# A change to a kernel

A Trainium2 kernel in raw Bass. Each change is traced through the code before it is run; then its result is given, and at the end why.

## The inputs

The reference program's inputs, by name, type and shape:

~~~text
x: float32 [1, 512, 512]
ctx_1024: float32 [1, 8192, 512]
itok_BxS_0_4095: int32 [1, 512]
itok_BxS2_1_4095: int32 [1, 8192]
L0_xattn_W_q: float32 [512, 512]
L0_xattn_b_q: float32 [512]
L0_xattn_W_kv: float32 [512, 1024]
L0_xattn_b_kv: float32 [1024]
L0_xattn_W_o: float32 [512, 512]
L0_xattn_b_o: float32 [512]
L0_attn_w_qkv: float32 [512, 1536]
L0_attn_w_o: float32 [512, 512]
L0_attn_log_scale: float32 [16]
L0_ffn_router_w: float32 [32, 512]
L0_ffn_router_bias: float32 [32]
L0_ffn_gate_w: float32 [32, 128, 512]
L0_ffn_up_w: float32 [32, 128, 512]
L0_ffn_down_w: float32 [32, 512, 128]
L0_ffn_sgate_w: float32 [512, 512]
L0_ffn_sup_w: float32 [512, 512]
L0_ffn_sdown_w: float32 [512, 512]
~~~

## The kernel

This version passes the check below. Parts that the changes do not touch are left out, as marked.

~~~python
import math
from contextlib import ExitStack
import concourse.bass as bass
from concourse import mybir
F32 = mybir.dt.float32
F32R = mybir.dt.float32r
BF16 = mybir.dt.bfloat16
I32 = mybir.dt.int32
ALU = mybir.AluOpType
ACT = mybir.ActivationFunctionType
AX = mybir.AxisListType.X
T = 512
D = 512
NCH = 16
NE = 36
SCALE = 1.0 / math.sqrt(32.0)
EPS = 1e-5
MAGIC = 12582912.0
INV2PI = 0.15915494309189535
P2A = 6.28125
P2B = 0.0019353071795864769
PI_LOW = 3.1415925
HALF_PI = 1.5707963267948966
NEG = -1.0e30
HALVES = [(i + 16) % 32 for i in range(32)]
UNITS = [(c, u) for c in range(NCH - 2) for u in range(8)]
UNITS += [(NCH - 2 + v % 2, 4 * h + u) for h in range(2) for v in range(2) for u in range(4)]
UNIT = {cu: n for n, cu in enumerate(UNITS)}
SINES, COSINES, LAYER_NORM = 12, 24, 36
QUERY_LOW = 12 * 14
ROPE = {12 * 7 + 1: (0, 0), 12 * 7 + 2: (0, 1), 12 * 9: (0, 2), 12 * 10: (0, 3)}
ROTATE_Q = {12 * 8 + 1: 0, 12 * 8 + 2: 1, 12 * 9 + 1: 2, 12 * 10 + 1: 3}
KEY_HIGH = {12 * 8 + 4: (0, 0), 12 * 9 + 6: (0, 1), 12 * 11 + 4: (0, 2), 12 * 12 + 8: (0, 3)}
QUERY_HIGH = {12 * 8 + 7: 0, 12 * 9 + 9: 1, 12 * 11 + 7: 2, 12 * 12 + 11: 3}
Y_HIGH, Y_LOW, KEY_LOW, SCORES, MAXIMA = {}, {}, {}, {}, {}
def first_key(c):
    return 8 * c - (4 if c == NCH - 1 else 0)
# ... lines 38 to 48 left out
HALF_STEPS = 16 * NCH
def step_of(k):
    return k // 16, k % 16 // 4, k % 4 // 2, k % 2
KEYS_READY = {(c_, g_): slot_ + 6 for slot_, (c_, g_) in KEY_HIGH.items()}
slot_ = 12 * 15 - 5
for k_ in range(-1, HALF_STEPS):
# ... lines 55 to 57 left out
    if k_ == 16 * (NCH - 1) - 1:
        FIRST_KEYS = slot_ + 6
    if k_ >= 16 * (NCH - 1) and k_ % 4 == 3:
        MAXIMA[slot_ + 2] = k_ % 16 // 4
SECOND_KEYS = 12 * 8 * NCH + 2
UNIT_SLOTS = 12 * len(UNITS)
SLOTS = max(*SCORES, *MAXIMA, SECOND_KEYS) + 1
LAST_VALUES = min(s_ for s_ in SCORES if s_ >= UNIT_SLOTS)
EXP_TABLE, FIRST_STACK, ROWS_AT = 12 * 13 + 9, 12 * 24 + 7, 12 * 126 + 5
STEPS = 2 * 4 * 4 * NCH
VALUES, queue_, due_ = {}, [], 0
def on_pe(kt):
    return kt % 8 == 7
def pieces_of(z):
    kt = z % 64
    pieces = [(z, q, True) for q in ((None,) if kt in (0, 63) else range(2))]
    if on_pe(kt):
        pieces += [(z, q, False) for q in ((None,) if kt == 7 else range(2))]
    return pieces
def last_piece(piece):
    return piece == pieces_of(piece[0])[-1]
def value_tiles(pieces):
    return [z for z, q, own in pieces if own and q != 0]
for p_ in range(STEPS):
    VALUES[p_] = []
    if p_ % 2:
        queue_ += pieces_of(p_ // 2)
    if p_ % 3 == 2:
        due_ = min(due_ + 27, 34)
        while due_ >= 8 and len(queue_) > 3 + p_ % 2 and 2 * queue_[0][0] + 4 <= p_:
            VALUES[p_].append(queue_.pop(0))
            due_ -= 8 * (2 if VALUES[p_][-1][1] is None else 1)
VALUES_END = queue_
def sums_done(z):
    g, kt = z // 64, z % 64
    return 56 * g + kt - kt // 8 + (not on_pe(kt))
SLOTS_1 = 2048
PAIRS = 32
NXS = 4
NO = 4
BUFFERS = 13
SLOT = [n % BUFFERS for n in range(34)]
def transfers(n):
    return len(halves(n - 1)) if 16 < n < 33 else 2 if SLOT[n] == BUFFERS - 1 else 1
def landed(n):
    return sum(16 * transfers(k) for k in range(n + 1) if SLOT[k] == SLOT[n])
def experts(n):
    return 32 if n == 0 else 34 if n == 33 else 2 * (n - 1)
def halves(i):
    return range(2 if i < PAIRS - 1 else 1)
def build(nc, A, out):
    with ExitStack() as top:
        program(nc, A, out, top)
def program(nc, A, out, top):
    def sem(name):
        return top.enter_context(nc.semaphore(name))
    def stack():
        st = ExitStack()
        def sb(name, shape, dt=F32):
            return st.enter_context(nc.sbuf_tensor(name, shape, dt))
        return st, sb
    def load(queue, to, of):
        to, of = (a.bitcast(F32) if a.dtype == F32R else a for a in (to, of))
        return queue.dma_start(to, of)
    pe, act, dve, pool, sp = nc.tensor, nc.scalar, nc.vector, nc.gpsimd, nc.sync
    kscr = nc.dram_tensor("kscr", (4, NCH, 2, 128, 512), F32, kind="Internal").ap()
    vscr = nc.dram_tensor("vscr", (4, NCH, 128, 512), F32, kind="Internal").ap()
    cscr = nc.dram_tensor("cscr", (8, 2, 2, 16, 2, 512), F32, kind="Internal").ap()
    qscr = nc.dram_tensor("qscr", (4, 128, 4, 512), F32, kind="Internal").ap()
    xscr = nc.dram_tensor("xscr", (512, 512), F32, kind="Internal").ap()
    oscr = nc.dram_tensor("oscr", (2048, 512), F32, kind="Internal").ap()
    tscr = nc.dram_tensor("tscr", (2 * SLOTS_1, 1), I32, kind="Internal").ap()
    PS = top.enter_context(nc.psum_tensor("PS", [128, 8, 512], F32))
# ... lines 131 to 134 left out
    X = sbp("X", [128, 4, 512])
# ... lines 136 to 145 left out
    R = [sbr(f"R{i}", [128, 4, 512], F32R) for i in range(4)]
# ... lines 147 to 150 left out
    wide_2 = sbc("wide_2", [128, 5120])
# ... lines 152 to 162 left out
    first, sb1 = stack()
# ... lines 164 to 182 left out
    NB = 4 * NCH
# ... lines 184 to 204 left out
    def turned(c, g, step):
        return 4 * (4 * (c - 1) + g) + step
    def scored(k):
        return k + 2
    def last_b(c, g):
        return 16 * c + 4 * g + 3
    def free_keys(c):
        return UNIT[c, 7] + 1
    def values_of(c):
        return y if c == NCH - 2 else vo
    def unit_bank(n):
        return (6, 7, 4, 5)[n % 4] if n < 8 else 6 + n % 2
    def y_low_ready(engine, c):
        if c < 2:
            engine.wait_ge(yl_dve, c + 1)
        else:
            engine.wait_ge(yl_pool, c - 1)
    def split_product(o, lh, ll, rh, rl):
        for k in range(4):
            pe.matmul(o, lh(k), rh(k), start=k == 0, stop=False)
            pe.matmul(o, lh(k), rl(k), start=False, stop=False)
            last = pe.matmul(o, ll(k), rh(k), start=False, stop=k == 3)
        return last
# ... lines 228 to 241 left out
    def first_pe():
# ... lines 243 to 245 left out
        for i in range(3):
            pe.matmul(PS[:, i, :], cosv[0:9, 128 * (i // 2):128 * (i // 2) + 128],
                      posf[:, (i % 2) * 512:(i % 2) * 512 + 512], start=True, stop=True).then_inc(pos_spread, 1)
        for i in range(6):
            pe.matmul(PS[:, 7, 0:128], ident[:, :], ident[:, :], start=True, stop=True)
        for n, (c, u) in enumerate(UNITS):
# ... lines 252 to 276 left out
            for m in range(12):
# ... lines 278 to 289 left out
                if 12 * n + m == ROWS_AT:
                    pe.wait_ge(kv_taken, n)
                    maxima_rows(0)
        pe.wait_ge(kv_taken, len(UNITS) - 1)
        for slot in range(UNIT_SLOTS, SLOTS):
            first_scores(slot)
# ... lines 296 to 318 left out
    def maxima_rows(g):
        pe.wait_ge(nm_done, g + 1)
        if g:
            pe.wait_ge(row_done, g)
        for qt in range(4):
            last = pe.transpose(PS[0:4, 7, qt * 128:(qt + 1) * 128], nm[:, g:16:4, qt], ident[:, :])
        last.then_inc(rows_made, 1)
# ... lines 326 to 373 left out
    def take_values(n):
        c, u = UNITS[n]
        act.copy(values_of(c)[:, :, (u - 4) * 128:(u - 3) * 128],
                 PS[:, unit_bank(n), :].rearrange("p (g n) -> p g n", g=4)).then_inc(kv_taken, 1)
# ... lines 378 to 426 left out
    def act_rows(g):
        act.wait_ge(rows_made, g + 1)
        act.copy(nmT[32 * g:32 * g + 4, :], PS[0:4, 7, :]).then_inc(row_done, 1)
    def first_dve():
# ... lines 431 to 437 left out
        for g in range(4):
            cols = slice(g * 128, (g + 1) * 128)
            dve.wait_ge(w_high, g + 1)
            dve.tensor_tensor(Wl[:, :, cols], wk[:, :, cols], Wh[:, :, cols].bitcast(F32), ALU.subtract).then_inc(w_low, 1)
        dve.wait_ge(const_in, 32)
        for i in range(3):
            dve.wait_ge(pos_spread, i + 1)
            dve.tensor_scalar(ang[:, i * 512:(i + 1) * 512], PS[:, i, :], cst[:, 0:1], None, ALU.mult).then_inc(angles, 1)
        dve.wait_ge(angles, 3)
        dve.tensor_scalar(nn[:, :], ang[:, :], INV2PI, MAGIC, ALU.mult, ALU.add).then_inc(angles, 1)
        dve.wait_ge(angles, 4)
        dve.tensor_scalar(nn[:, :], nn[:, :], MAGIC, None, ALU.subtract).then_inc(angles, 1)
        dve.wait_ge(angles, 5)
        dve.scalar_tensor_tensor(ang[:, :], nn[:, :], -P2A, ang[:, :], ALU.mult, ALU.add).then_inc(angles, 1)
# ... lines 452 to 463 left out
        for n in range(len(UNITS)):
            if n == 7:
                for t in range(4):
                    cols = slice(t * 128, (t + 1) * 128)
                    dve.wait_ge(xT_high, t + 1)
                    dve.tensor_tensor(xl[:, :, cols], PS[:, t, :].rearrange("p (c n) -> p c n", c=4),
                                      xh[:, :, cols].bitcast(F32), ALU.subtract).then_inc(xT_low, 1)
            for m in range(12):
                first_dve_side(12 * n + m)
        for slot in range(UNIT_SLOTS, SLOTS):
            first_dve_side(slot)
    def first_dve_side(slot):
# ... lines 476 to 529 left out
        if slot in MAXIMA:
            g = MAXIMA[slot]
            dve.wait_ge(max_taken, last_b(NCH - 1, g) + 1)
            dve.tensor_reduce(nm[:, g:16:4, :], mpart[:, g:16:4, :, :], AX, ALU.max, negate=True).then_inc(nm_done, 1)
    def larger(k):
        c, g, qp, which = step_of(k)
        for j in range(2):
            for t in range(2):
                last = dve.tensor_tensor_reduce(
                    out=rel[k % 2][:, j, t, :], in0=PS[:, 2 * (k % 2) + j, 256 * t:256 * t + 256], in1=rel[k % 2][:, j, t, :],
                    scale=1.0, scalar=NEG, op0=ALU.add, op1=ALU.max,
                    accum_out=mpart[:, 4 * (2 * which + j) + g, 2 * qp + t, c:c + 1])
        return last
# ... lines 543 to 588 left out
    def load_y(c):
        load(sp, y[:, :, :], A["y"][c].rearrange("p (k n) -> p k n", k=4)).then_inc(y_in, 16)
    def load_cs(c):
        for r in range(0, 128, 32):
            load(sp, cs[c % 2][r:r + 32, :, :],
                 cscr[c // 2, c % 2].rearrange("s f t n -> (s f) t n")).then_inc(cs_in[c % 2], 16)
    def load_queries(g):
        for i, part in enumerate((0, 1, 0)):
            for j, to in enumerate((Wh, Wl)):
                load(sp, to[32 * i:32 * i + 32, :, :].rearrange("p a b -> p (a b)")
                     .rearrange("p (h g n) -> p h g n", h=2, g=4)[:, :, g, :],
                     qscr[part].rearrange("(j h p) g n -> p j h g n", j=2, h=2)[:, j, :, g, :]).then_inc(stack_in[g], 16)
    def load_rows(g):
        sp.wait_ge(row_done, g + 1)
        for j, to in enumerate((Wh, Wl)):
            load(sp, to[96:97, :, :].rearrange("p a b -> p (a b)")
                 .rearrange("p (h g n) -> p h g n", h=2, g=4)[:, :, g, :],
                 nmT[32 * g + 2 * j:32 * g + 2 * j + 2, :]).then_inc(stack_in[g], 16)
    def load_k(n):
        g, c, i = n // NCH, n % NCH, n % 3
        for row, part in ((0, 0), (32, 0), (64, 1)):
            load(sp, kp[i][row:row + 32, :, :],
                 kscr[g, c, part].rearrange("(h p) n -> p h n", h=4)).then_inc(k_in[i], 16)
    def load_v(n):
        load(sp, vt[n % 3], vscr[n // NCH, n % NCH].rearrange("p (j n) -> p j n", j=4)).then_inc(v_in[n % 3], 16)
# ... lines 614 to 692 left out
    P = [sb2(f"P{i}", [128, 4, 512]) for i in range(4)]
# ... lines 694 to 698 left out
    on = [sb2("on0", [128, 512]), o3]
    bo = sb2("bo", [128, 512])
    O, DEN = PS[:, 6, :], PS[:, 7, :]
# ... lines 702 to 708 left out
    def Qs(ix):
        if ix % 4 == 0:
            return first_stack[0:97, ix // 4, :]
        x_, o_ = (Wh, Wl)[ix // 8], ix % 8 * 512
        return x_[0:97, o_ // 1024, o_ % 1024:o_ % 1024 + 512]
    def scores_done(s):
        return 2 * s + 2
    def second_pe():
        pe.wait_ge(relued, HALF_STEPS)
        pe.wait_ge(consts, 1)
        for p in range(STEPS):
# ... lines 720 to 736 left out
            if p == 5:
                pe.wait_ge(kv_taken, len(UNITS))
            if p in (5, 7, 9):
                maxima_rows(p // 2 - 1)
# ... lines 741 to 750 left out
        cols = slice(0, 512) if q is None else slice(256 * q, 256 * q + 256)
# ... lines 752 to 770 left out
    def denominators(g):
        pe.wait_ge(summed, 56 * (g + 1))
        for i in range(2):
            for hd in range(4):
                ins = pe.matmul(PS[32 * hd:32 * hd + 32, 7, :], ones[:, :], acc[g % 2][i][:, hd, :],
                                start=False, stop=i == 1)
        ins.then_inc(den_made, 1)
# ... lines 778 to 806 left out
    def take_output(g):
        act.wait_ge(o_made, g + 1)
        if g > 1:
            act.wait_ge(oT_low, g - 1)
        act.copy(on[g % 2][:, :], O).then_inc(o_taken, 1)
    def split_output(g):
        act.wait_ge(o_scaled, 2 * g + 2)
        act.activation(R[0][:, g, :], on[g % 2][:, :], ACT.Identity, bias=cst[:, 16 + g:17 + g]).then_inc(oT_high, 1)
    def second_dve():
        dve.wait_ge(k_turned, turned(NCH - 1, 3, 4))
        for p in range(STEPS):
            if p % 2:
                add_up(p // 2)
            for z in value_tiles(VALUES[p]):
                if z >= 64 and z % 64 == 2:
                    scale_output(z // 64 - 1)
                if z >= 64 and z % 64 == 6:
                    low_output(z // 64 - 1)
# ... lines 825 to 842 left out
    def scale_output(g):
        o = on[g % 2]
        dve.wait_ge(den_made, g + 1)
        dve.reciprocal(rec[:, :], DEN).then_inc(o_scaled, 1)
        dve.wait_ge(o_scaled, 2 * g + 1)
        dve.wait_ge(o_taken, g + 1)
        dve.tensor_tensor(o[:, :], o[:, :], rec[:, :], ALU.mult).then_inc(o_scaled, 1)
    def low_output(g):
        dve.wait_ge(oT_high, g + 1)
        dve.scalar_tensor_tensor(R[1][:, g, :], on[g % 2][:, :], cst[:, 16 + g:17 + g], R[0][:, g, :].bitcast(F32),
                                 ALU.add, ALU.subtract).then_inc(oT_low, 1)
# ... lines 854 to 937 left out
    V2 = sbe("V2", [128, 4, 512])
# ... lines 939 to 954 left out
    PT = [sbq(f"PT{j}", [128, 4, 512 - 128 * j]) for j in range(4)]
# ... lines 956 to 970 left out
    w_lows, split3 = sem("w_lows"), sem("split3")
    pair_in = [sem(f"pair_in{i}") for i in range(BUFFERS)]
    slot_of = [first_pair[:, :], Wp[:, 0, :], Wp[:, 1, :], Wp[:, 2, :], wide[:, 9216:12288]]
    def load_pair(n):
        e = experts(n)
        load(sp, slot_of[SLOT[n]].rearrange("p (e n) -> p e n", e=2),
             A["w_e"][e:e + 2].rearrange("e p n -> p e n")).then_inc(pair_in[SLOT[n]], 16)
    ROWS = [slice(32 * hd, 32 * hd + 32) for hd in range(4)]
    TILES = (((3, 0),), ((2, 0),), ((1, 0), (0, 256)))
    def blocks(u, half):
        return [(qt, off, j) for qt, off in TILES[u % 3] for j in range(qt + 1)][2 * half:2 * half + 2]
    def turn_on_act(half, n):
        return half == 0 and n == 1
    SIDE, BY_ACT, BY_DVE, ON_ACT = {}, [], [], []
    def side_use(key, on_act):
        SIDE[key] = len(ON_ACT)
        ON_ACT.append(on_act)
        BY_ACT.append(sum(ON_ACT))
        BY_DVE.append(len(ON_ACT) - sum(ON_ACT))
    def side_turn(u, half):
        for n in range(len(blocks(u, half))):
            side_use(("turn", u, half, n), turn_on_act(half, n))
# ... lines 993 to 1010 left out
    def side_bank(k):
        return (1, 6, 0)[k % 3]
    def side_emptied(engine, k):
        if ON_ACT[k]:
            engine.wait_ge(side_act, BY_ACT[k])
        else:
            engine.wait_ge(side_dve, BY_DVE[k])
    def last_turn(u):
        return SIDE["turn", u, 1, len(blocks(u, 1)) - 1]
    def out_products(qt, o, parts, first, last):
        for k in parts:
            for i, (a_, b_) in enumerate(((0, 2), (0, 3), (1, 2))):
                ins = pe.matmul(o, R[a_][:, k, qt * 128:(qt + 1) * 128], R[b_][:, k, :],
                                start=first and k == parts[0] and i == 0, stop=last and k == parts[-1] and i == 2)
        return ins
    def keep_busy(n, x, spare):
        for _ in range(n):
            pe.matmul(PS[:, spare, :], x[:, 0, 0:128], x[:, 0, :], start=True, stop=True)
    def turn_input(nth, made):
        for t in range(4):
            pe.wait_ge(norms, 17 * nth + 14 + t)
            for c in range(4):
                ins = pe.transpose(PS[:, 4 + t, c * 128:(c + 1) * 128], xn2[:, t, c * 128:(c + 1) * 128], ident[:, :])
            ins.then_inc(made, 1)
    def third_pe():
# ... lines 1036 to 1040 left out
        for qt in range(3):
            out_products(qt, PS[:, qt, :], (3,), False, True).then_inc(outs, 1)
        out_products(3, PS[:, 3, :], (0, 1, 2, 3), True, True).then_inc(outs, 1)
        pe.wait_ge(early_high, 1)
        keep_busy(13, wh[0], 4)
# ... lines 1046 to 1070 left out
        pe.wait_ge(split3, 6)
        pe.wait_ge(w_lows, 16)
        pe.wait_ge(raised, 23)
        out_products(0, PS[:, 2, :], (0, 1, 2), True, False)
# ... lines 1075 to 1081 left out
        for qt in range(3):
            out_products(qt, PS[:, 2 + qt, :], (3,), False, True).then_inc(outs, 1)
        out_products(3, PS[:, 5, :], (0, 1, 2, 3), True, True).then_inc(outs, 1)
        keep_busy(13, R[3], 0)
        turn_input(1, xT2_made)
    def project(part, u):
        k_ = SIDE["project", part, u]
        if u == 0:
            pe.wait_ge(w_lows, 4 * part + 4)
        if k_ > 2:
            side_emptied(pe, k_ - 3)
        cols = slice(u * 128, (u + 1) * 128)
# ... lines 1094 to 1127 left out
    def turn_over(u, half):
        if half == 0:
            pe.wait_ge(raised, 2 * u + 2)
        for n, (qt, off, j) in enumerate(blocks(u, half)):
            k = SIDE["turn", u, half, n]
            side_emptied(pe, k - 3)
            for hd in range(4):
                ins = pe.transpose(PS[:, side_bank(k), 128 * hd:128 * hd + 128],
                                   P2[u % 3][:, hd, off + 128 * j:off + 128 * j + 128], ident[:, :])
            ins.then_inc(side_made, 1)
# ... lines 1138 to 1155 left out
    def split_high(made, high):
        for t in range(4):
            act.wait_ge(made, t + 1)
            act.copy(R[0][:, :, t * 128:(t + 1) * 128],
                     PS[:, 4 + t, :].rearrange("p (c n) -> p c n", c=4)).then_inc(high, 1)
# ... lines 1161 to 1210 left out
    def take_projection(part, u):
        k = SIDE["project", part, u]
        act.wait_ge(side_made, k + 1)
        if part == 0:
            act.mul(qk[0][:, u, :], PS[:, side_bank(k), :], SCALE).then_inc(side_act, 1)
        else:
            act.copy((qk[1] if part == 1 else V2)[:, u, :], PS[:, side_bank(k), :]).then_inc(side_act, 1)
    def raise_scores(u, hp):
        act.wait_ge(shifts, 2 * u + hp + 1)
        if u > 2 and hp == 0:
            act.wait_ge(side_made, last_turn(u - 3) + 1)
        for hd in (2 * hp, 2 * hp + 1):
            for qt, off in TILES[u % 3]:
                w = 128 * (qt + 1)
                c = 16 * (u // 3) + 4 * qt + hd
                ins = act.activation(P2[u % 3][:, hd, off:off + w], PS[:, 2 + hd, off:off + w], ACT.Exp,
                                     bias=nmx[:, c:c + 1], accum_out=den[:, c:c + 1])
        ins.then_inc(raised, 1)
    def turned_to(qt, j):
        return PT[j][:, :, 128 * (qt - j):128 * (qt - j) + 128]
    def take_turned(u):
        qt, off, j = blocks(u, 0)[1]
        k = SIDE["turn", u, 0, 1]
        act.wait_ge(side_made, k + 1)
        if u > 2:
            act.wait_ge(pv2_made, u // 3)
        act.copy(turned_to(qt, j), PS[:, side_bank(k), :].rearrange("p (h n) -> p h n", h=4)).then_inc(side_act, 1)
    def take_shares(g):
        k = SIDE["share", g]
        act.wait_ge(side_made, k + 1)
        if g > 1:
            act.wait_ge(at_done, g - 1)
        act.copy(rt[g % 2][:, :], PS[:, side_bank(k), :]).then_inc(side_act, 1)
# ... lines 1244 to 1257 left out
    def split_low(high, low):
        for t in range(4):
            cols = slice(t * 128, (t + 1) * 128)
            dve.wait_ge(high, t + 1)
            dve.tensor_tensor(R[1][:, :, cols], PS[:, 4 + t, :].rearrange("p (c n) -> p c n", c=4),
                              R[0][:, :, cols].bitcast(F32), ALU.subtract).then_inc(low, 1)
    def third_dve():
        dve.wait_ge(den_made, 4)
# ... lines 1266 to 1317 left out
    def shift(u, hp):
        dve.wait_ge(scored, 2 * u + hp + 1)
        for qt, off in TILES[u % 3]:
            w = 128 * (qt + 1)
            c = 16 * (u // 3) + 4 * qt + 2 * hp
            ins = dve.tensor_reduce(nmx[:, c:c + 2], PS[:, 2 + 2 * hp:4 + 2 * hp, off:off + w], AX, ALU.max, negate=True)
        ins.then_inc(shifts, 1)
    def empty_turned(u, half):
        for n, (qt, off, j) in enumerate(blocks(u, half)):
            if turn_on_act(half, n):
                continue
            k = SIDE["turn", u, half, n]
            dve.wait_ge(side_made, k + 1)
            if u > 2 and u % 3 == 0 and half == 0:
                dve.wait_ge(pv2_made, u // 3)
            dve.tensor_copy(turned_to(qt, j), PS[:, side_bank(k), :].rearrange("p (h n) -> p h n", h=4)).then_inc(side_dve, 1)
    def weighted(g):
# ... lines 1335 to 1344 left out
        if g == 0:
            dve.wait_ge(w_lows, 12)
        dve.tensor_tensor(at_[:, g, :], PS[:, 7, :], rt[g % 2][:, :], ALU.mult).then_inc(at_done, 1)
    def third_pool():
        pool.wait_ge(den_made, 4)
        pool.memset(ones_b[:, :], 1.0).then_inc(blank, 1)
        for i in range(2):
            pool.wait_ge(early_high, i + 1)
            for k in range(4):
                pool.tensor_tensor(wl[i][:, k, :], W0[i][:, k, :], wh[i][:, k, :].bitcast(F32), ALU.subtract).then_inc(w_lows, 1)
        pool.wait_ge(router_in, 80)
        pool.tensor_copy(tri_b[:, :], tri[:, :]).then_inc(blank, 1)
        pool.wait_ge(vw_high, 1)
        for k in range(4):
            pool.tensor_tensor(wl[2][:, k, :], at_[:, k, :], wh[2][:, k, :].bitcast(F32), ALU.subtract).then_inc(w_lows, 1)
        pool.wait_ge(side_made, SIDE["project", 2, 3] + 1)
        pool.wait_ge(qw_in, 48)
        for k in range(4):
            pool.tensor_copy(R[2][:, k, :], W0[0][:, k, :]).then_inc(wo2_high, 1)
            pool.wait_ge(wo2_high, k + 1)
            pool.tensor_tensor(R[3][:, k, :], W0[0][:, k, :], R[2][:, k, :].bitcast(F32), ALU.subtract).then_inc(w_lows, 1)
        for g in range(3):
            pool.wait_ge(at_done, g + 1)
# ... lines 1368 to 1370 left out
    def third_sp():
# ... lines 1372 to 1375 left out
        load(sp, rb[:, :], A["router_b"].to_broadcast([128, 32])).then_inc(router_in, 16)
        sp.wait_ge(w_lows, 4)
        load(sp, W0[0][:, :, :], A["w_o"].rearrange("(k p) n -> p k n", p=128)).then_inc(qw_in, 16)
        load(sp, rows[:, :], A["c_rows"].to_broadcast([128, 230])).then_inc(router_in, 16)
# ... lines 1380 to 1397 left out
    M = sbm("M", [128, 4, 32])
# ... lines 1399 to 1415 left out
    cmp_ = sbm("cmp", [128, 1024])
    steps = cmp_[:, 0:224].rearrange("p (e s) -> p e s", e=32)
    diag = cmp_[:, 0:256].rearrange("p (j m) -> p j m", j=2)
    wj = sbm("wj", [128, 4, 4])
    wsum = sbm("wsum", [128, 4])
    hs = [sbm(f"hs{i}", [128, 512]) for i in range(2)]
    in_pair = hs[1][:, :].rearrange("p (c n) -> p c n", c=16)
    sgs = sbm("sgs", [128, 512])
    xs = [sbm(f"xs{i}", [128, 512]) for i in range(NXS)]
    xsT = [sbm(f"xsT{i}", [128, 4, 128]) for i in range(4)]
    sg = [sbm(f"sg{i}", [128, 128]) for i in range(2)]
    h = [sbm(f"h{i}", [128, 128]) for i in range(3)]
    hT = [sbm(f"hT{i}", [128, 128]) for i in range(2)]
    O_ = sbm("O_", [128, NO, 512])
    O = [O_[:, i, :] for i in range(NO)]
    in_row = O_[:, :, :].rearrange("p i n -> p (i n)").rearrange("p (c n) -> p c n", c=16)
    Wq = sbm("Wq", [128, 3, 3072])
    slot_of += [wide[:, 3072 * i:3072 * (i + 1)] for i in range(2)]
    slot_of += [wide_2[:, 0:3072]]
    slot_of += [Wq[:, i, :] for i in range(3)]
    slot_of += [wide[:, 6144:9216]]
    last_buffer = [wide_2[:, 3072:4608], V2[:, :, :].rearrange("p t d -> p (t d)")[:, 0:1536]]
    G = plain.rearrange("p (t j d) -> p t j d", t=4, j=4)
    first_rows, gap_rows, tile_rows, step_rows = rows[:, 0:32], rows[:, 32:64], rows[:, 64:95], rows[:, 95:102]
    numbers = rows[:, 102:230]
    table = PS[:, 7, 256:256 + PAIRS]
    def weights(n, b):
        if SLOT[n] == BUFFERS - 1:
            return last_buffer[b]
        return slot_of[SLOT[n]][:, 1536 * b:1536 * (b + 1)]
    def gate_up(n, b, k):
        return weights(n, b)[:, 0:1024].rearrange("p (u k n) -> p u k n", u=2, k=4)[:, :, k, :]
    def load_of(i):
        return 1 + i
    def hidden_made(i):
        return 2 + i + 1
    def products_made(i):
        return 4 + i + 1
    SHARED_HIDDEN = (1, 2, 2 + PAIRS + 1, 2 + PAIRS + 2)
    SHARED_MADE = (2, 4, 4 + PAIRS + 2, 4 + PAIRS + 4)
    x_kept, x_out = sem("x_kept"), sem("x_out")
    xs_in = [sem(f"xs_in{i}") for i in range(NXS)]
    o_out = [sem(f"o_out{i}") for i in range(NO)]
    g_in = [sem(f"g_in{t}") for t in range(4)]
    g_half = sem("g_half")
    routed, ranks, shared_out = sem("routed"), sem("ranks"), sem("shared_out")
    table_made = sem("table_made")
    xs_turned, gu_made, h_turned, out_made = sem("xs_turned"), sem("gu_made"), sem("h_turned"), sem("out_made")
    exps_done, silu_done, o_done, diag_done = sem("exps_done"), sem("silu_done"), sem("o_done"), sem("diag_done")
    choice, shares4, listed = sem("choice"), sem("shares4"), sem("listed")
    xsT_done, h_made, hT_done, x_done = sem("xsT_done"), sem("h_made"), sem("hT_done"), sem("x_done")
    SHARED = ((4, 5), (2, 3), (6, 7), (4, 5))
    SHARED_IN = ((0, 0), (0, 1), (33, 0), (33, 1))
    def shared_products(e):
        pe.wait_ge(pair_in[SLOT[SHARED_IN[e][0]]], landed(SHARED_IN[e][0]))
        for i in range(2):
            for k in range(4):
                if e == 0 and i == 0 and k == 2:
                    rank_choices()
                if e == 1 and i == 1 and k == 1:
                    fill_table()
                ins = pe.matmul(PS[:, SHARED[e][i], :], weights(*SHARED_IN[e])[:, i * 512 + k * 128:i * 512 + (k + 1) * 128],
                                xT[:, k, :], start=k == 0, stop=k == 3)
            ins.then_inc(gu_made, 1)
    def shared_down(e):
        pe.wait_ge(h_made, e + 1)
        for t in range(4):
            if e == 0 and t == 2:
                pe.wait_ge(h_made, 2)
            ins = pe.matmul(PS[:, t, :], hs[e % 2][:, t * 128:(t + 1) * 128], weights(*SHARED_IN[e])[:, 1024:1536],
                            start=e == 0, stop=e == 1)
        ins.then_inc(shared_out, 1)
    def fill_table():
        pe.wait_ge(listed, 9)
        for n in range(16):
            ins = pe.matmul(table, in_row[:, n, :], in_pair[:, n, :], start=n == 0, stop=n == 15)
        ins.then_inc(table_made, 1)
    def last_parts():
        pe.wait_ge(xsT_done, PAIRS)
        shared_products(2)
        pe.wait_ge(h_made, hidden_made(PAIRS - 1))
        shared_products(3)
        pe.wait_ge(hT_done, PAIRS)
        pe.wait_ge(o_done, PAIRS)
        for e in (2, 3):
            pe.wait_ge(h_made, SHARED_HIDDEN[e])
            for t in range(4):
                ins = pe.matmul(PS[:, t, :], hs[e % 2][:, t * 128:(t + 1) * 128], weights(33, e - 2)[:, 1024:1536],
                                start=e == 2, stop=e == 3 and t < 3)
                if e == 3 and t < 3:
                    ins.then_inc(shared_out, 1)
        pe.wait_ge(diag_done, 2)
        pe.wait_ge(g_in[3], 16)
        for j in (2, 3):
            ins = pe.matmul(PS[:, 3, :], diag[:, j - 2, :], G[:, 3, j, :], start=False, stop=j == 3)
        ins.then_inc(shared_out, 1)
    def rank_choices():
        pe.wait_ge(choice, 14)
        pe.wait_ge(blank, 2)
        for to in range(4):
            for t in range(to + 1):
                pe.matmul(PS[:, 6, 32 * to:32 * to + 32], (tri_b if t == to else ones_b)[:, :], Mb[:, t, :],
                          start=t == 0, stop=t == to)
        for t in range(4):
            ins = pe.matmul(PS[:, 7, 128:160], ones_b[:, :], Mb[:, t, :], start=t == 0, stop=t == 3)
        ins.then_inc(ranks, 1)
    def turn_tokens(i):
        pe.wait_ge(xs_in[i % NXS], 16 * (i // NXS + 1))
        if i > 1:
            pe.wait_ge(xsT_done, i - 1)
        for k in range(4):
            ins = pe.transpose(PS[:, 6 + i % 2, k * 128:(k + 1) * 128], xs[i % NXS][:, k * 128:(k + 1) * 128], ident[:, :])
        ins.then_inc(xs_turned, 1)
    def pair_products(i):
        n = load_of(i)
        pe.wait_ge(xsT_done, i + 1)
        pe.wait_ge(pair_in[SLOT[n]], landed(n))
        if i > 1:
            pe.wait_ge(h_made, hidden_made(i - 2))
        for k in range(4):
            for b in halves(i):
                ins = pe.matmul(PS[64 * b:64 * b + 64, 4 + i % 2, 0:256], xsT[i % 4][:, k, 64 * b:64 * b + 64],
                                gate_up(n, b, k), start=k == 0, stop=k == 3)
        ins.then_inc(gu_made, 1)
    def turn_hidden(i):
        r = 64 * len(halves(i))
        pe.wait_ge(h_made, hidden_made(i))
        if i > 1:
            pe.wait_ge(hT_done, i - 1)
        else:
            pe.wait_ge(x_done, i + 1)
        pe.transpose(PS[:, i % 2, 0:r], h[i % 3][0:r, :], ident[0:r, 0:r]).then_inc(h_turned, 1)
    def pair_down(i):
        n = load_of(i)
        pe.wait_ge(hT_done, i + 1)
        if i > 1:
            pe.wait_ge(o_done, i - 1)
        else:
            pe.wait_ge(x_done, i + 3)
        for b in halves(i):
            ins = pe.matmul(PS[64 * b:64 * b + 64, 2 + i % 2, :], hT[i % 2][:, 64 * b:64 * b + 64],
                            weights(n, b)[:, 1024:1536], start=True, stop=True)
        ins.then_inc(out_made, 1)
    def fourth_pe():
        pe.wait_ge(router_in, 80)
        for t in range(4):
            pe.wait_ge((xT2_act, xT2_dve)[t % 2], t // 2 + 1)
            for k in range(4):
                ins = pe.matmul(PS[:, 1, 32 * t:32 * t + 32], xT[:, k, t * 128:(t + 1) * 128], rw[:, k, :],
                                start=k == 0, stop=k == 3)
        ins.then_inc(routed, 1)
        shared_products(0)
        shared_products(1)
        shared_down(0)
        turn_tokens(0)
        shared_down(1)
        turn_tokens(1)
        for i in range(0, PAIRS + 2, 2):
            older = [z for z in (i - 3, i - 2) if z >= 0]
            for z in older:
                turn_hidden(z)
            for z in (i + 2, i + 3):
                if z < PAIRS:
                    turn_tokens(z)
            for z in older:
                pair_down(z)
            for z in (i, i + 1):
                if z < PAIRS:
                    pair_products(z)
        turn_hidden(PAIRS - 1)
        pair_down(PAIRS - 1)
        last_parts()
    def fourth_act():
        act.wait_ge(norms, 34)
        load(act, xscr.rearrange("(t p) d -> p t d", p=128), xn2[:, :, :]).then_inc(x_kept, 16)
        act.wait_ge(choice, 15)
        for t in range(4):
            act.activation(exps[:, t, :], lg[:, t, :], ACT.Exp, bias=shift4[:, t:t + 1],
                           accum_out=total[:, t:t + 1]).then_inc(exps_done, 1)
        shared_silu(0)
        shared_silu(1)
        for i in range(0, PAIRS + 2, 2):
            for z in (i - 3, i - 2):
                if z >= 0:
                    keep_output(z)
            for z in (i, i + 1):
                if z < PAIRS:
                    silu(z)
        keep_output(PAIRS - 1)
        act.wait_ge(shares4, 12)
        for j in (2, 3):
            act.mul(diag[:, j - 2, :], ident[:, :], wj[:, 3, j:j + 1]).then_inc(diag_done, 1)
        shared_silu(2)
        shared_silu(3)
    def shared_silu(e):
        act.wait_ge(gu_made, SHARED_MADE[e] - 1)
        if e:
            act.wait_ge(h_made, SHARED_HIDDEN[e - 1])
        act.activation(sgs[:, :], PS[:, SHARED[e][0], :], ACT.Silu).then_inc(silu_done, 1)
    def silu(i):
        r = 64 * len(halves(i))
        act.wait_ge(gu_made, products_made(i))
        if i > 1:
            act.wait_ge(h_made, hidden_made(i - 2))
        act.activation(sg[i % 2][0:r, :], PS[0:r, 4 + i % 2, 0:128], ACT.Silu).then_inc(silu_done, 1)
    def keep_output(z):
        r = 64 * len(halves(z))
        act.wait_ge(out_made, z + 1)
        if z >= NO:
            act.wait_ge(o_out[z % NO], 16 * (z // NO))
        act.copy(O[z % NO][0:r, :], PS[0:r, 2 + z % 2, :]).then_inc(o_done, 1)
    def of_tokens(a):
        return a.rearrange("p (o e) -> p o e", o=1).to_broadcast([128, 4, 32])
    def choose():
# ... lines 1630 to 1644 left out
        dve.wait_ge(choice, 12)
        dve.tensor_scalar(Mb[:, :, :], M[:, :, :], -3.0e38, None, ALU.is_equal).then_inc(choice, 2)
        dve.tensor_scalar(shift4[:, :], m8[:, :, 0], -1.0, None, ALU.mult).then_inc(choice, 1)
    def give_slots():
        rank, count = PS[:, 6, 0:128].rearrange("p (t e) -> p t e", t=4), PS[:, 7, 128:160]
# ... lines 1650 to 1675 left out
    def list_slots():
        def spread(a, n):
            return a.rearrange("p (c o) -> p c o", o=1).to_broadcast([128, 16, n])
        def of_choices(a, n):
            return a.rearrange("p (o n) -> p o n", o=1).to_broadcast([128, 16, n])
        dve.wait_ge(choice, 33)
        dve.tensor_scalar(low[:, :, :], at_slot[:, :, :], 127, None, ALU.bitwise_and).then_inc(listed, 1)
        dve.tensor_scalar(at_slot[:, :, :], at_slot[:, :, :], 7, None, ALU.logical_shift_right).then_inc(listed, 1)
        dve.wait_ge(listed, 1)
        dve.tensor_copy(lowf[:, :], low[:, :, :].rearrange("p t j -> p (t j)")).then_inc(listed, 1)
# ... lines 1686 to 1694 left out
    def list_choices():
        dve.wait_ge(table_made, 1)
        dve.tensor_scalar(nobody[:, :], table, 0.0, float(1 << 20), ALU.is_equal, ALU.mult).then_inc(listed, 1)
        dve.wait_ge(listed, 10)
        dve.scalar_tensor_tensor(whose[:, :], table, -1.0, nobody[:, :], ALU.add, ALU.add).then_inc(listed, 1)
        dve.wait_ge(listed, 11)
        dve.tensor_scalar(whose_x[:, :], whose[:, :], 2, None, ALU.logical_shift_right).then_inc(listed, 1)
    def find_owners():
        c3 = cmp_[:, 0:992].rearrange("p (k e) -> p k e", e=32)
        dve.tensor_tensor(c3, tiles[1][:, 32:64].rearrange("p (o e) -> p o e", o=1).to_broadcast([128, 31, 32]),
                          tile_rows.rearrange("p (k o) -> p k o", o=1).to_broadcast([128, 31, 32]), ALU.is_le).then_inc(shares4, 1)
        dve.wait_ge(shares4, 1)
        dve.tensor_reduce(owner[:, :], c3, AX, ALU.add).then_inc(shares4, 1)
        dve.wait_ge(shares4, 2)
        dve.tensor_scalar(w_expert[:, :], owner[:, :], 31.0, None, ALU.min).then_inc(shares4, 1)
    def weigh_choices():
        c4 = cmp_[:, 0:512].rearrange("p (t j e) -> p t j e", t=4, j=4)
# ... lines 1712 to 1727 left out
        dve.wait_ge(shares4, 9)
        dve.tensor_scalar(wsum[:, :], wsum[:, :], 1e-12, None, ALU.max).then_inc(shares4, 1)
        dve.wait_ge(shares4, 10)
        dve.reciprocal(wsum[:, :], wsum[:, :]).then_inc(shares4, 1)
# ... lines 1732 to 1734 left out
    def shared_hidden(e):
        dve.wait_ge(silu_done, SHARED_HIDDEN[e])
        dve.wait_ge(gu_made, SHARED_MADE[e])
        if e > 1:
            dve.wait_ge(shared_out, e - 1)
        dve.tensor_tensor(hs[e % 2][:, :], sgs[:, :], PS[:, SHARED[e][1], :], ALU.mult).then_inc(h_made, 1)
    def empty_tokens(i):
        dve.wait_ge(xs_turned, i + 1)
        if i > 3:
            dve.wait_ge(gu_made, products_made(i - 4))
        dve.tensor_copy(xsT[i % 4][:, :, :], PS[:, 6 + i % 2, :].rearrange("p (k n) -> p k n", k=4)).then_inc(xsT_done, 1)
    def gate_hidden(i):
        r = 64 * len(halves(i))
        dve.wait_ge(silu_done, hidden_made(i))
        if i > 2:
            dve.wait_ge(h_turned, i - 2)
        dve.tensor_tensor(h[i % 3][0:r, :], sg[i % 2][0:r, :], PS[0:r, 4 + i % 2, 128:256],
                          ALU.mult).then_inc(h_made, 1)
    def keep_turned(z):
        r = 64 * len(halves(z))
        dve.wait_ge(h_turned, z + 1)
        if z > 1:
            dve.wait_ge(out_made, z - 1)
        dve.tensor_copy(hT[z % 2][:, 0:r], PS[:, z % 2, 0:r]).then_inc(hT_done, 1)
    def fourth_dve():
# ... lines 1760 to 1768 left out
        empty_tokens(1)
        dve.wait_ge(shared_out, 2)
        for t in range(4):
            dve.tensor_tensor(X[:, t, :], X[:, t, :], PS[:, t, :], ALU.add).then_inc(x_done, 1)
# ... lines 1773 to 1797 left out
        for t in range(4):
            dve.wait_ge(shared_out, 2 + t + 1)
            dve.wait_ge(x_done, 4 * t + 8 if t < 3 else 18)
            dve.tensor_tensor(X[:, t, :], X[:, t, :], PS[:, t, :], ALU.add).then_inc(x_done, 1)
    def fetch_tokens(i):
        if i >= NXS:
            pool.wait_ge(xs_turned, i - NXS + 1)
        pool.indirect_dma_start(xs[i % NXS][:, :], None, xscr, bass.IndirectOffsetOnAxis(ap=whose_x[:, i:i + 1], axis=0),
                                bounds_check=511, oob_is_err=False).then_inc(xs_in[i % NXS], 16)
    def store_outputs(i):
        r = 64 * len(halves(i))
        pool.wait_ge(o_done, i + 1)
        pool.indirect_dma_start(oscr, bass.IndirectOffsetOnAxis(ap=whose[0:r, i:i + 1], axis=0), O[i % NO][0:r, :], None,
                                bounds_check=2047, oob_is_err=False).then_inc(o_out[i % NO], 16)
    def fourth_pool():
        pool.wait_ge(xT2_act, 2)
        pool.wait_ge(xT2_dve, 2)
        for i in range(NXS):
            ins = pool.memset(xs[i][:, :], 0.0)
        ins.then_inc(blank, 1)
        pool.wait_ge(listed, 12)
        pool.wait_ge(x_kept, 16)
        pool.wait_ge(blank, 3)
        for i in range(NXS):
            fetch_tokens(i)
        for i in range(-2, PAIRS + 2, 2):
            for z in (i + 2 + NXS, i + 3 + NXS):
                if z < PAIRS:
                    fetch_tokens(z)
            for z in (i - 3, i - 2):
                if z >= 0:
                    store_outputs(z)
        store_outputs(PAIRS - 1)
    def load_further(n, b):
        k = 2 * (n - 17) + b
        e = sp.value_load(w_expert[0:1, k:k + 1], min_val=0, max_val=31)
        load(sp, weights(n, b), A["w_e"][bass.ds(e, 1)].rearrange("e p n -> (e p) n")).then_inc(pair_in[SLOT[n]], 16)
    def load_half(n, b):
        load(sp, weights(n, b), A["w_e"][experts(n) + b]).then_inc(pair_in[SLOT[n]], 16)
    def fourth_sp():
        sp.wait_ge(outs, 8)
        sp.wait_ge(at_low, 1)
        sp.wait_ge(w_lows, 16)
        for n in range(5, 11):
            load_pair(n)
        load_half(12, 0)
        sp.wait_ge(xT2_act, 2)
        sp.wait_ge(xT2_dve, 2)
        load_pair(11)
        sp.wait_ge(xs_in[0], 16)
        sp.wait_ge(x_kept, 16)
        load_half(12, 1)
        sp.wait_ge(shares4, 3)
        for n in range(13, 34):
            if n == 13:
                sp.wait_ge(shared_out, 2)
            else:
                sp.wait_ge(out_made, n - 13)
            if n < 17 or n == 33:
                load_pair(n)
            else:
                for b in halves(n - 1):
                    load_further(n, b)
        for i in range(NO):
            sp.wait_ge(o_out[i], 16 * len(range(i, PAIRS, NO)))
        sp.wait_ge(out_made, PAIRS)
        chosen = oscr.rearrange("(t p j) d -> t p j d", p=128, j=4)
        load(sp, G[:, 0, 0:2, :], chosen[0, :, 0:2, :]).then_inc(g_half, 16)
        load(sp, G[:, 0, 2:4, :], chosen[0, :, 2:4, :]).then_inc(g_in[0], 16)
        for t in range(1, 4):
            load(sp, G[:, t, :, :], chosen[t]).then_inc(g_in[t], 16)
        for t in range(4):
            sp.wait_ge(x_done, 18 + t + 1)
            load(sp, out[0, t * 128:(t + 1) * 128, :], X[:, t, :]).then_inc(x_out, 16)
        sp.wait_ge(x_out, 64)
    fourth_pe()
    fourth_act()
    fourth_dve()
    fourth_pool()
    fourth_sp()
    fourth.close()
    last_.close()
    cross.close()
    base.close()
def kernel(**inputs):
# ... lines 1883 to 1886 left out
    I = {k: np.asarray(v) for k, v in inputs.items()}
# ... lines 1888 to 1900 left out
    cols = np.concatenate([perm, 512 + perm, 1024 + np.arange(512)])
# ... lines 1902 to 1938 left out
    down = np.concatenate([I["L0_ffn_down_w"].transpose(0, 2, 1),
                           I["L0_ffn_sdown_w"].reshape(512, 4, 128).transpose(1, 2, 0)])
    w_e = np.empty((NE, 128, 1536), f)
# ... lines 1942 to 1946 left out
    feed, A = {}, {}
    for name, a in ar.items():
        a = np.ascontiguousarray(a)
        feed["in_" + name] = a
        A[name] = nc.dram_tensor("in_" + name, a.shape, _mybir.dt.from_np(a.dtype), kind="ExternalInput").ap()
    out = nc.dram_tensor("out_0", (1, 512, 512), _mybir.dt.float32, kind="ExternalOutput").ap()
# ... lines 1953 to 1956 left out
~~~

## The check

Each version is built for the chip and then run in the instruction-level simulator with its race detector on. The run must end, and the outputs must be finite and agree with the reference within bounds. A version can fail by a data race, a semaphore race, a deadlock, NaN or inf, wrong values, a read of memory that it has not written, or a refusal by the build. The simulator fills memory that was never written with NaN and refuses most reads of bytes that still belong to an earlier tile.

## Change 1, to the kernel above

~~~diff
--- before.py
+++ after.py
@@ -97,8 +97,15 @@
 NO = 4
 BUFFERS = 13
 SLOT = [n % BUFFERS for n in range(34)]
+EXTRA = 13
+APART = ((13, 1), (14, 0), (14, 1), (15, 0), (15, 1), (16, 0), (16, 1))
 def transfers(n):
-    return len(halves(n - 1)) if 16 < n < 33 else 2 if SLOT[n] == BUFFERS - 1 else 1
+    if n < BUFFERS:
+        return 2 if n == BUFFERS - 1 else 1
+    return sum(2 if (n, b) in APART else 3 if (b, place_of(n, b)) == (0, EXTRA) else 1
+               for b in (range(2) if n == 33 else halves(n - 1)))
+def place_of(n, b):
+    return n % BUFFERS if b else n % (BUFFERS + 1)
 def landed(n):
     return sum(16 * transfers(k) for k in range(n + 1) if SLOT[k] == SLOT[n])
 def experts(n):
@@ -1439,12 +1446,19 @@
     first_rows, gap_rows, tile_rows, step_rows = rows[:, 0:32], rows[:, 32:64], rows[:, 64:95], rows[:, 95:102]
     numbers = rows[:, 102:230]
     table = PS[:, 7, 256:256 + PAIRS]
+    extra = [wide_2[:, 4608:5120], V2[:, :, :].rearrange("p t d -> p (t d)")[:, 1536:2048], cmp_[:, 512:1024]]
     def weights(n, b):
-        if SLOT[n] == BUFFERS - 1:
+        if place_of(n, b) == BUFFERS - 1:
             return last_buffer[b]
-        return slot_of[SLOT[n]][:, 1536 * b:1536 * (b + 1)]
+        return slot_of[place_of(n, b)][:, 1536 * b:1536 * (b + 1)]
+    def in_extra(n, b):
+        return b == 0 and place_of(n, b) == EXTRA
     def gate_up(n, b, k):
-        return weights(n, b)[:, 0:1024].rearrange("p (u k n) -> p u k n", u=2, k=4)[:, :, k, :]
+        if in_extra(n, b):
+            return [(u, extra[u].rearrange("p (k n) -> p k n", k=4)[:, k, :]) for u in range(2)]
+        return [(None, weights(n, b)[:, 0:1024].rearrange("p (u k n) -> p u k n", u=2, k=4)[:, :, k, :])]
+    def down(n, b):
+        return extra[2] if in_extra(n, b) else weights(n, b)[:, 1024:1536]
     def load_of(i):
         return 1 + i
     def hidden_made(i):
@@ -1467,7 +1481,8 @@
     SHARED = ((4, 5), (2, 3), (6, 7), (4, 5))
     SHARED_IN = ((0, 0), (0, 1), (33, 0), (33, 1))
     def shared_products(e):
-        pe.wait_ge(pair_in[SLOT[SHARED_IN[e][0]]], landed(SHARED_IN[e][0]))
+        if e % 2 == 0:
+            pe.wait_ge(pair_in[SLOT[SHARED_IN[e][0]]], landed(SHARED_IN[e][0]))
         for i in range(2):
             for k in range(4):
                 if e == 0 and i == 0 and k == 2:
@@ -1534,8 +1549,10 @@
             pe.wait_ge(h_made, hidden_made(i - 2))
         for k in range(4):
             for b in halves(i):
-                ins = pe.matmul(PS[64 * b:64 * b + 64, 4 + i % 2, 0:256], xsT[i % 4][:, k, 64 * b:64 * b + 64],
-                                gate_up(n, b, k), start=k == 0, stop=k == 3)
+                for u, w in gate_up(n, b, k):
+                    cols = slice(0, 256) if u is None else slice(128 * u, 128 * u + 128)
+                    ins = pe.matmul(PS[64 * b:64 * b + 64, 4 + i % 2, cols], xsT[i % 4][:, k, 64 * b:64 * b + 64],
+                                    w, start=k == 0, stop=k == 3)
         ins.then_inc(gu_made, 1)
     def turn_hidden(i):
         r = 64 * len(halves(i))
@@ -1554,7 +1571,7 @@
             pe.wait_ge(x_done, i + 3)
         for b in halves(i):
             ins = pe.matmul(PS[64 * b:64 * b + 64, 2 + i % 2, :], hT[i % 2][:, 64 * b:64 * b + 64],
-                            weights(n, b)[:, 1024:1536], start=True, stop=True)
+                            down(n, b), start=True, stop=True)
         ins.then_inc(out_made, 1)
     def fourth_pe():
         pe.wait_ge(router_in, 80)
@@ -1577,12 +1594,15 @@
             for z in (i + 2, i + 3):
                 if z < PAIRS:
                     turn_tokens(z)
+            if i == PAIRS - 2:
+                pair_products(i)
             for z in older:
+                if z == PAIRS - 2:
+                    turn_hidden(PAIRS - 1)
                 pair_down(z)
             for z in (i, i + 1):
-                if z < PAIRS:
+                if z < PAIRS and (z != i or i != PAIRS - 2):
                     pair_products(z)
-        turn_hidden(PAIRS - 1)
         pair_down(PAIRS - 1)
         last_parts()
     def fourth_act():
@@ -1831,33 +1851,70 @@
     def load_further(n, b):
         k = 2 * (n - 17) + b
         e = sp.value_load(w_expert[0:1, k:k + 1], min_val=0, max_val=31)
-        load(sp, weights(n, b), A["w_e"][bass.ds(e, 1)].rearrange("e p n -> (e p) n")).then_inc(pair_in[SLOT[n]], 16)
+        w_e = A["w_e"][bass.ds(e, 1)].rearrange("e p n -> (e p) n")
+        if in_extra(n, b):
+            load_extra(w_e, n, range(3))
+        else:
+            load(sp, weights(n, b), w_e).then_inc(pair_in[SLOT[n]], 16)
+    def load_extra(w_e, n, parts):
+        for x in parts:
+            load(sp, extra[x], w_e[:, 512 * x:512 * x + 512]).then_inc(pair_in[SLOT[n]], 16)
     def load_half(n, b):
         load(sp, weights(n, b), A["w_e"][experts(n) + b]).then_inc(pair_in[SLOT[n]], 16)
+    def load_gate_up(n, b):
+        load(sp, weights(n, b)[:, 0:1024], A["w_e"][experts(n) + b][:, 0:1024]).then_inc(pair_in[SLOT[n]], 16)
+    def load_down(n, b):
+        load(sp, weights(n, b)[:, 1024:1536], A["w_e"][experts(n) + b][:, 1024:1536]).then_inc(pair_in[SLOT[n]], 16)
     def fourth_sp():
+        sp.wait_ge(w_lows, 16)
+        load_pair(7)
+        load_half(12, 0)
         sp.wait_ge(outs, 8)
         sp.wait_ge(at_low, 1)
-        sp.wait_ge(w_lows, 16)
-        for n in range(5, 11):
+        for n in (5, 6, 8, 9, 10):
             load_pair(n)
-        load_half(12, 0)
         sp.wait_ge(xT2_act, 2)
         sp.wait_ge(xT2_dve, 2)
         load_pair(11)
-        sp.wait_ge(xs_in[0], 16)
         sp.wait_ge(x_kept, 16)
         load_half(12, 1)
+        sp.wait_ge(gu_made, SHARED_MADE[0])
+        load_extra(A["w_e"][experts(13)], 13, (0, 1))
+        load_gate_up(14, 0)
         sp.wait_ge(shares4, 3)
-        for n in range(13, 34):
-            if n == 13:
-                sp.wait_ge(shared_out, 2)
+        load_extra(A["w_e"][experts(13)], 13, (2,))
+        sp.wait_ge(gu_made, SHARED_MADE[1])
+        load_gate_up(13, 1)
+        sp.wait_ge(shared_out, 1)
+        load_down(14, 0)
+        sp.wait_ge(shared_out, 2)
+        load_down(13, 1)
+        for i in range(2):
+            sp.wait_ge(gu_made, products_made(i))
+            load_gate_up(14 + i, 1)
+            load_gate_up(15 + i, 0)
+        sp.wait_ge(out_made, 1)
+        load_down(14, 1)
+        load_down(15, 0)
+        sp.wait_ge(gu_made, products_made(2))
+        load_gate_up(16, 1)
+        sp.wait_ge(out_made, 2)
+        load_down(15, 1)
+        load_down(16, 0)
+        sp.wait_ge(out_made, 3)
+        load_down(16, 1)
+        for n in range(17, 34):
+            sp.wait_ge(out_made, n - 14)
+            if n == 33:
+                load_half(n, 0)
             else:
+                load_further(n, 0)
+            if n == 33 or len(halves(n - 1)) > 1:
                 sp.wait_ge(out_made, n - 13)
-            if n < 17 or n == 33:
-                load_pair(n)
-            else:
-                for b in halves(n - 1):
-                    load_further(n, b)
+                if n == 33:
+                    load_half(n, 1)
+                else:
+                    load_further(n, 1)
         for i in range(NO):
             sp.wait_ge(o_out[i], 16 * len(range(i, PAIRS, NO)))
         sp.wait_ge(out_made, PAIRS)
~~~

### Trace

1. The hunks, in the diff's order.
- `transfers`, `place_of`, `APART`, `EXTRA`: half b=0 of load n now lives in place n % 14 and half b=1 in n % 13. `SLOT`, and so the semaphore `pair_in[SLOT[n]]`, stays n % 13.
- `extra`, `weights`, `gate_up`, `down`: place 13 is three 512-column pieces in `wide_2`, `V2` and `cmp_`.
- `shared_products`: waits on `pair_in` only for even e.
- `pair_products`, `pair_down`: loop over the pieces from `gate_up`, writing bank 4 + i % 2.
- `fourth_pe`: the tail is reordered.
- `load_*`, `fourth_sp`: loads are split and issued earlier, and the wait on `xs_in[0]` is removed.

2. Do the transfer counts match the loads issued?
- n=13: (13,0) gives 3 and (13,1) gives 2, so 5. The code issues extras 0, 1, 2, one gate_up and one down.
- n=14, 15, 16: 4 each. The gate_up and down calls for both halves of each appear once.
- n=27: 27 % 14 = 13, so 3 + 1, and `load_further` calls `load_extra` with three parts.
- n=32 has one half, so 1. n=33 has 2.

`landed(14)` = 16 + 64 = 80. The counts agree.

3. Are the bytes of each place free?
- (14,0) takes `slot_of[0][:, 0:1536]`, which held load 0, b=0. Its gate/up part loads after `gu_made` 2 and its down part after `shared_out` 1.
- (13,1) waits on `gu_made` 4 and `shared_out` 2.
- (14,1) and (15,0) use place 1, after `products_made(0)` = 5 and `out_made` 1.
- (15,1) and (16,0) use place 2, after 6 and `out_made` 2.
- (16,1) uses place 3, after 7 and `out_made` 3.
- For n=17, half 0 replaces load 3 after `out_made` 3 (pair 2), and half 1 replaces load 4 after `out_made` 4 (pair 3).
- For n=27, the extras were last read by pair 12, and `out_made` 13 covers that.

The data in these places is ordered.

4. Are the new areas free?
- `cmp_[:, 512:1024]` is part of `c3` (0:992) in `find_owners`. Its reduction brings `shares4` to 2, and part 2 loads after `shares4` 3. The later `c4` and `diag` stay below 512.
- `V2` columns 1536:2048 load after `gu_made` 2, which PE raises after its third-stage products; matmuls complete in program order.
- `load_half(12, 1)` loses `xs_in[0]` but keeps `xT2_act` and `xT2_dve`, whose input PE transposes at the end of `third_pe`.
- `load_pair(7)` and `load_half(12, 0)` enter `wide_2` after `w_lows` 16 alone. Other users of `wide_2`, including columns 4608:5120, are in left-out lines.

5. Does the new PE tail deadlock? At i=30 it runs `pair_products(30)`, then downs 27 and 28, then products 31. `pair_products(30)` needs `xsT_done` 31 and `hidden_made(28)`, and both are produced from earlier PE work. At i=32 it runs turns 29 and 30, down 29, turn 31, down 30, then down 31. `turn_hidden(31)` waits on `hT_done` 30, which follows turn 29. The hidden DVE order is not judged, and no cycle shows in the printed lines.

6. Can a wait on `pair_in` be met by another load's increments? For n ≥ 17, half 0 issues after `out_made` n-14, which is pair n-15's down. The older load on that semaphore, n-13, is waited for in `pair_products(n-14)`. In PE order, products z+1 always precede down z: z=2 has products 3 at i=2 and down 2 at i=4. These are ordered.

7. The same question for the early loads. `load_extra(..., 13, (0, 1))` increments `pair_in[0]` after `gu_made` 2. PE's e=0 wait for 16 was passed by then, and the e=1 wait is gone. That semaphore is ordered.

`load_gate_up(14, 0)` increments `pair_in[SLOT[14]]` = `pair_in[1]`, also after `gu_made` 2. Load 1 uses `pair_in[1]` too, and its wait is `pe.wait_ge(pair_in[SLOT[n]], landed(n))` in `pair_products(0)`, with `landed(1)` = 16. PE reaches that line only after `shared_products(1)`, both `shared_down` calls and two `turn_tokens` calls. Nothing printed makes SP wait for load 1 or for PE's wait before it issues load 14's first transfer.

So the wait for 16 can be met by a mixture of load 1's and load 14's increments. The Trainium skill's DMA page warns of exactly this: two DMAs in flight that share one semaphore can fill each other's count, and completion is not FIFO per issuing engine. `load_down(14, 0)` after `shared_out` 1 does the same.

8. The pattern recurs. `load_gate_up(15, 0)` increments `pair_in[2]` after `gu_made` 5, that is after `pair_products(0)`, while load 2's wait for 16 stands in `pair_products(1)`. `load_gate_up(16, 0)` increments `pair_in[3]` after `gu_made` 6, while load 3's wait stands in `pair_products(2)`. The places moved to a period of 14 while the semaphores kept 13.

9. Are the split gate/up matmuls sound? For n=13, pair 12, b=0, both pieces write partitions 0:64 of bank 4. At k=0, u=0 starts on columns 0:128, then u=1 starts on 128:256. The skill's PSUM page says a first matmul clears the written-bits over the whole 2 KiB bank in the quadrants it writes. The bits of columns 0:128 are therefore clear when u=0 returns at k=1 with start False, and it overwrites. The k=0 share of the gate is lost. Pair 26 (n=27) repeats it. On a chip the result is finite but wrong.

10. Weighing. On a chip step 9 gives wrong values on every schedule, if the run gets that far. Step 7 comes earlier in the same run: an increment of `pair_in[1]` that nothing orders with PE's wait for 16, which the race detector is there to report. The forecast is a semaphore race first, with wrong values behind it.

Verdict before the run: it fails with a semaphore race (chance of passing: 4 in 100).

### Result

The version failed with a semaphore race.

~~~text
SemaphoreRace: PE (I-17395) waits for semaphore $208 pair_in1 >= 16, which can be met by SP (I-17284) (incremented it to 16) and also by SP (I-19111) (incremented it to 48): on hardware the wait may pass after either.
~~~

## Trying a fix

Steps 7 and 8 found it: `pair_in1` is `pair_in[1]`, I-17284 is load 1, and I-19111, reaching 48, is `load_down(14, 0)`. SP must wait for loads 1, 2 and 3 before reusing their semaphores. Step 9's second clearing is mended too.

~~~diff
--- before.py
+++ after.py
@@ -1548,10 +1548,11 @@
         if i > 1:
             pe.wait_ge(h_made, hidden_made(i - 2))
-        for k in range(4):
-            for b in halves(i):
-                for u, w in gate_up(n, b, k):
-                    cols = slice(0, 256) if u is None else slice(128 * u, 128 * u + 128)
-                    ins = pe.matmul(PS[64 * b:64 * b + 64, 4 + i % 2, cols], xsT[i % 4][:, k, 64 * b:64 * b + 64],
-                                    w, start=k == 0, stop=k == 3)
+        for x in range(len(gate_up(n, 0, 0))):
+            for k in range(4):
+                for b in halves(i):
+                    for u, w in gate_up(n, b, k)[x:x + 1]:
+                        cols = slice(0, 256) if u is None else slice(128 * u, 128 * u + 128)
+                        ins = pe.matmul(PS[64 * b:64 * b + 64, 4 + i % 2, cols], xsT[i % 4][:, k, 64 * b:64 * b + 64],
+                                        w, start=k == 0, stop=k == 3)
         ins.then_inc(gu_made, 1)
     def turn_hidden(i):
@@ -1881,4 +1882,5 @@
         sp.wait_ge(gu_made, SHARED_MADE[0])
         load_extra(A["w_e"][experts(13)], 13, (0, 1))
+        sp.wait_ge(pair_in[1], landed(1))
         load_gate_up(14, 0)
         sp.wait_ge(shares4, 3)
@@ -1893,4 +1895,5 @@
             sp.wait_ge(gu_made, products_made(i))
             load_gate_up(14 + i, 1)
+            sp.wait_ge(pair_in[2 + i], landed(2 + i))
             load_gate_up(15 + i, 0)
         sp.wait_ge(out_made, 1)
~~~

Each early increment now follows the increments that PE's wait for 16 counts, so that wait can be met only by its own load. Loads 1 to 3 need nothing from the delayed loads, so no cycle shows. The gate group now ends before the up group starts, and a later clearing of written-bits leaves its data alone. The main risk left is an earlier user of `wide_2` in left-out lines, behind `load_pair(7)` or the extra piece; a pass is likelier. Chance of passing: 72 in 100.

The patched version failed with a data race.

~~~text
RaceCondition: Single-core race (core 0)
WRITE(wide) without proper synchronization with prior op READ(wide) which is PE instruction #8199, but this WRITE is only synchronized with PE instructions through #8198. The current op is SDMA packets on HWDGE queue of SP (qSPDynamicHW) engines 0,1,2,3,4,5,6,7,8,9,10,11,12,13,14,15 (#507 on engine 0).
Prior Instruction I-18140 :  PE Matmult wait:S[pair_in7]>=80 out=[dt.float32@PS_set+3072:[[4096, 128], [1, 512]]] in=[dt.float32@xT_set:[[2048, 128], [1, 512]], dt.float32@wide_set:[[12288, 128], [1, 128]]] start_tensor_calc=True stop_tensor_calc=False tile_size=(128, 128) tile_position=(0, 0) 
[cut]
~~~

### A second try, on top of the first

The semaphore race is gone, and a data race that it hid now shows. The READ is PE #8199, I-18140: waiting for `pair_in7` >= 80, it is the first matmul of `shared_products(2)`, into bank 6. The change moved half 0 of load 33 from place 7 in `wide_2` to place 33 % 14 = 5, the first 1536 columns of `wide`. The WRITE is an SP transfer; its end is cut. Likely it is a load of `G`, a view of `plain`, whose definition is left out but which likely lies in `wide`. SP issues these after `out_made` 32 alone, which precedes `last_parts`. A repair must keep load 33 out of `wide`; place 7 again suffices. Delaying `G` might close a cycle through left-out DVE lines. Load 21 last holds that half, so SP must wait for `out_made` 21.

~~~diff
--- before.py
+++ after.py
@@ -106,5 +106,5 @@
                for b in (range(2) if n == 33 else halves(n - 1)))
 def place_of(n, b):
-    return n % BUFFERS if b else n % (BUFFERS + 1)
+    return n % BUFFERS if b or n == 33 else n % (BUFFERS + 1)
 def landed(n):
     return sum(16 * transfers(k) for k in range(n + 1) if SLOT[k] == SLOT[n])
@@ -1908,5 +1908,5 @@
         load_down(16, 1)
         for n in range(17, 34):
-            sp.wait_ge(out_made, n - 14)
+            sp.wait_ge(out_made, n - 12 if n == 33 else n - 14)
             if n == 33:
                 load_half(n, 0)
~~~

Both halves of load 33 then lie in `wide_2[:, 0:3072]`, outside `wide`. `out_made` 21 covers pair 20, the last reader of load 21, and pair 19, the last reader of load 20's half 1. `landed(33)` stays 16 + 32 + 32 = 80, and no pair's down up to that count needs load 33, so no deadlock arises. The remaining risk is a late clash in left-out lines or wrong values, since this run ended before its outputs were compared. A pass is clearly likelier. Chance of passing: 85 in 100.

The patched version passed the check.

The simulator confirms that both races are gone; nothing was run on a chip. The patch cures them. "after `out_made` 32 alone" is false: SP also waits for each `o_out[i]` at 128, which still does not cover `last_parts`. That `G` lies in `wide` was a guess, since the definition of `plain` is left out. It fits the message: among SP's printed transfers, only those of `G` write on-chip memory after the last pair's down. "must keep load 33 out of `wide`" is too strong: ordering the loads of `G` after the reads of load 33 would also remove the race, if it closed no cycle, and that was not tried. Load 33 gives up its early place: both halves now wait for `out_made` 21, where half 1 needs 20. No run tested the matmul reordering alone.

## Why change 1 failed

An increment that a wait did not count is safe when it is ordered after the wait, or after the increments that the wait counted. Before the change the first held: load 14 waited for `out_made` 1, which follows PE's wait. The patch supplies the second.

A chip is exposed too: the Trainium skill's DMA page says a later DMA's engine completions can fill an earlier DMA's count, so PE could read load 1's weights unlanded (not run).

The second fault has another rule: a load must be ordered after the last read of the bytes that it overwrites, and a count of pair downs does not cover reads that PE makes after the last of them. Before the change `SLOT[33]` = 7 kept load 33 out of `wide`.

The trace in hindsight. The forecast was right, and for the right cause, which step 7 decided.

Step 7 has one false count: "two `turn_tokens` calls". PE makes four before `pair_products(0)`: 0 and 1 before the loop, then 2 and 3 at i = 0. The finding is unaffected. Step 1 is also wrong on `pair_down`: it does not loop over the pieces from `gate_up`, but takes `down(n, b)` in one matmul per half and writes bank 2 + i % 2.

Step 3 closes with "The data in these places is ordered", yet it never places load 33. Its half 0 in place 5 was the data race of the second run, and step 10 did not foresee it.

Step 8's cases on `pair_in[2]` and `pair_in[3]` follow from the code; no message named them. Step 9's lost k = 0 share for pairs 12 and 26 follows from the PSUM page. It was mended in the first try, and the run before that ended with the semaphore race, so no run showed it.

Step 4 left users of `wide_2` open, and step 5 the DVE order behind the new tail. The patched version keeps the early `load_pair(7)` and `load_half(12, 0)`, the extra pieces and the tail, so its pass settles these for the check.

To carry over. When a change gives buffers a new rotation period or issues a load earlier, check that each increment of the load's semaphore comes after the consumer's wait for the previous load on that same semaphore, or after the increments which that wait counts. Then follow the new rotation to its last load, and check who next writes the bytes where it ends up.
